# A change to a kernel

A Trainium2 kernel in raw Bass. Each change is traced through the code before it is run; then its result is given, and at the end why.

## The inputs

From the reference program:

~~~python
kernel_name = 'mk_gnn_resnorm_d1_gnn_r8_2b60a8'
~~~

The reference program's inputs, by name, type and shape:

~~~text
x: float32 [1250, 512]
src: int32 [40000]
dst: int32 [40000]
edge_attr_3: float32 [40000, 3]
edge_weight: float32 [40000]
L0_gnn_W1: float32 [128, 128]
L0_gnn_b1: float32 [128]
L0_gnn_W2: float32 [20, 384]
L0_gnn_b2: float32 [384]
L0_gnn_W3: float32 [128, 384]
L0_gnn_b3: float32 [384]
L0_gnn_U: float32 [128, 128]
L0_gnn_V: float32 [128, 128]
L0_gnn_Wu1: float32 [256, 128]
L0_gnn_bu1: float32 [128]
L0_gnn_Wu2: float32 [128, 384]
L0_gnn_bu2: float32 [384]
~~~

## The kernel

This version passes the check below. Parts that the changes do not touch are left out, as marked.

~~~python
from contextlib import ExitStack
import concourse.bass as bass
from concourse import mybir
import numpy as np
F32 = mybir.dt.float32
F32R = mybir.dt.float32r
BF16 = mybir.dt.bfloat16
I32 = mybir.dt.int32
U16 = mybir.dt.uint16
F16 = mybir.dt.float16
ALU = mybir.AluOpType
ACT = mybir.ActivationFunctionType
AX = mybir.AxisListType
P = 128
R_CUT = 1.4415
N_RBF = 20
EPS = 1e-5
MAGIC = 1.5 * 2.0 ** 23
TWO_PI = float(np.nextafter(np.float32(2 * np.pi), np.float32(0)))
TJ = 4
GE = TJ * P
SPAN = 32
GROUP = 6
WIDE = 8
SLOT_PAIRS = 8
STAGES = 4
KEY_STEP = 4096
QUAD = 4
PIECE_PAIRS = 20
CELL = 84
WINDOW = 64
STACK_BUFS = 4
EARLY_BLOCKS = 8
MARGIN = 500
SCRATCH = 20736
SIDE = 9328
HIGH_AT = 256
REST_AT = 1280
STAT_AT = 2560
FILTER_BANKS = 3
TABLES = 6
WORK_TABLES = 4
def build(nc, x, src, dst, ea, ew, W1, b1, W2, b2, W3, b3, U, V, Wu1, bu1, Wu2, bu2, out):
    N, D = x.shape
    E = src.shape[0]
    C = W1.shape[0]
    C3 = 3 * C
    TW = C3 + 2 * C
    NW = -(-N // P)
    NFULL = N // P
    NTAIL = N - NFULL * P
    NT = -(-E // P)
    NGF = E // GE
    ETAIL = E - NGF * GE
    GR = 81
    NPAD = NW * P
    THIRDS = ((0, 512), (512, 1024), (1024, NPAD))
    WINDOWS = ((0, 4), (4, 8), (8, NW))
    PAIRS = -(-NT // 2)
    QUADS = -(-PAIRS // 2)
    PIECES = -(-PAIRS // PIECE_PAIRS)
    PIECE_TILES = 2 * PIECE_PAIRS
    PIECE_QUADS = PIECE_TILES // QUAD
    GP = GROUP // 2
    NG = -(-PAIRS // GP)
    LG = PAIRS // GP
    NCOL = GR * TJ
    LAST_BASE = N
    TCOL = N + SPAN
    EXTRA = -(-N // SPAN)
    TABLE_STEPS = 10
    FIRST_SPLITS = 2
    FAR = 2.0 ** 20
    KEYS = NW * SPAN
    ZB = 21
    SUM_ROWS = P * ZB * 256 // C
    THIRD = -(-NPAD // 3)
    SUMMED_BY = [-(-((w + 1) * P * E // N + MARGIN) // (GROUP * P)) for w in range(EARLY_BLOCKS)]
    FIRST_SLOT = [GP * n + 8 + (GP * n) % 2 for n in SUMMED_BY]
# ... lines 80 to 82 left out
    node_table = nc.dram_tensor("node_table", (NPAD, TW), F32, kind="Internal").ap()
    sum_rows = nc.dram_tensor("sum_rows", (SUM_ROWS, C), F32, kind="Internal").ap()
    sum_nodes = sum_rows.rearrange("(n k) c -> n k c", k=4)
    with ExitStack() as ctx:
        def sb(name, shape, dt=F32):
            return ctx.enter_context(nc.sbuf_tensor(name, shape, dt))
        def sem(name):
            return ctx.enter_context(nc.semaphore(name))
        psum = ctx.enter_context(nc.psum_tensor("psum", [P, 8, 512], F32))
        bank = [psum[:, i, :] for i in range(8)]
        class Region:
            def __init__(self, ap, width):
                self.ap, self.width, self.at = ap, width, 0
            def cut(self, width, dt=F32, rows=P):
                words = width if dt in (F32, I32) else -(-width // 2)
                a = self.ap[0:rows, self.at:self.at + words]
                self.at += words
                assert self.at <= self.width
                if dt in (BF16, F16, U16):
                    return a.bitcast(dt)[:, 0:width]
                return a if dt == F32 else a.bitcast(dt)
        def next_at():
            return -(-nc.sbuf_base // 32) * 32
# ... lines 106 to 110 left out
        def rounded(name, shape, at):
            return nc.alloc_sbuf_tensor_at(name, [P] + shape, F32R, offset=at)
        def regions():
            return (Region(scratch, SCRATCH), Region(work, NW * D + 2 * TJ * TW), Region(side, SIDE))
# ... lines 115 to 183 left out
        STARTS = r_rad.at
# ... lines 185 to 216 left out
        stacks = r_rad.cut(STACK_BUFS * QUAD * P, BF16).rearrange("p (b t e) -> p b t e", b=STACK_BUFS, t=QUAD)
        LOOP_AT = max(STARTS, NW * D)
# ... lines 219 to 242 left out
        S = {n: sem(n) for n in names}
# ... lines 244 to 246 left out
        B = {n: sem(n) for n in block_names}
# ... lines 248 to 251 left out
        L = {n: sem(n) for n in loop_names}
        gathered = [sem(f"gathered{s}") for s in range(SLOT_PAIRS)]
        EARLY_BANKS = (7, 0, 1, 2, 3, 6)
        LATE_BANKS = (4, 5, 7, 0)
        EARLY = len(EARLY_BANKS)
        def out_bank(d):
            return EARLY_BANKS[d] if d < EARLY else LATE_BANKS[d - EARLY]
        def block_bank(w):
            return bank[7] if w < EARLY_BLOCKS else bank[4 + w - EARLY_BLOCKS]
        def kept(bufs, w):
            return bufs[int(w == EARLY_BLOCKS)]
        def before(w):
            return {0: None, EARLY_BLOCKS: None, EARLY_BLOCKS + 1: EARLY_BLOCKS - 1}.get(w, w - 1)
        def at_slots(offset):
            return {f + offset: w for w, f in enumerate(FIRST_SLOT)}
        def high_part(w):
            return update_high[:, w + 7 if w < EARLY_BLOCKS else w - EARLY_BLOCKS, :]
        def group_of(pair):
            return min(pair // GP, LG - 1)
        def pairs_by(n):
            return PAIRS if n == LG - 1 else GP * (n + 1)
        def through(n, b, of=2):
            return (n + of - 1 - b) // of
        def filter_bank(w):
            return bank[5 + w % FILTER_BANKS]
        def piece_slots(k):
            first = [s for s in range(PIECE_PAIRS) if s % 2 == 0]
            return {(first if p == 1 else [s for s in range(PIECE_PAIRS * (p - 1) - 5, PAIRS) if s % GP == 0])[k]: p
                    for p in range(1, PIECES)}
        def after(slots):
            return {s + 1: p for s, p in slots.items()}
        def piece_cells(p, k, n=1):
            return cells[:, p % 2, :, k * N_RBF:(k + n) * N_RBF]
        def high_half(p, k):
            halves = cells[:, p % 2].bitcast(BF16).rearrange("p t (e h) -> p t e h", h=2)
            return halves[:, :, k * N_RBF:(k + 1) * N_RBF, 1]
        def passes_needed(eng):
            eng.wait_ge(S["ranges_set"], 1)
            return eng.value_load(rounds[0:1, 0:1], min_val=0, max_val=1)
        def next_pass(eng, r):
            eng.sem_inc(S["pass_done"], 1)
            eng.wait_ge(S["pass_go"], r + 1)
            eng.sem_inc(S["pass_begun"], 1)
        def again(eng):
            eng.wait_ge(B["update_made"], 2 * EARLY_BLOCKS)
            eng.sem_inc(S["again_ready"], 1)
            eng.wait_ge(S["again_go"], 1)
            eng.sem_inc(S["again_begun"], 1)
        block = ctx.enter_context(nc.Block())
        @block.sync
        def _(sp):
            def load_rows(a, b_, width, done):
                sp.dma_start(a[0:NGF, :], b_[0:NGF * GE * width].rearrange("(g f) -> g f", f=GE * width)).then_inc(done, 16)
                sp.dma_start(a[NGF:NGF + 1, 0:ETAIL * width],
                             b_[NGF * GE * width:E * width].rearrange("(g f) -> g f", g=1)).then_inc(done, 16)
            def on_rows(b_, rows_):
                return b_.rearrange("(a f) -> a f", a=1).to_broadcast((rows_, C3))
# ... lines 309 to 328 left out
            def nodes_of(n):
                sp.reg_load(at_reg, base_i[0:1, n:n + 1])
                at = sp.snap(at_reg, min_val=0, max_val=LAST_BASE)
                return sum_nodes[bass.ds(at, SPAN), :, :]
            def block_sums(w):
                return sum_nodes[w * P:(w + 1) * P, :, :].rearrange("p k c -> p (k c)")
            def read_sums(w):
                if w >= 2:
                    sp.wait_ge(B["x1_made"], 2 * (w - 2) + 2)
                sp.dma_start(x1[:, w, :], block_sums(w)).then_inc(sums_in[w % 2], 16)
            def store_sums(first):
                for n in range(LG):
                    into = nodes_of(n)
# ... lines 342 to 352 left out
            def load_weights():
                sp.dma_start(wu1[:, :, :], Wu1.rearrange("(k p) f -> p k f", p=P)).then_inc(S["ld_weights"], 16)
                sp.dma_start(bu1c[:, :], bu1.rearrange("(p a) -> p a", a=1)).then_inc(S["ld_weights"], 16)
                sp.wait_ge(S["filter_made"], NW)
                sp.dma_start(wu2[:, :], Wu2).then_inc(S["ld_weights"], 16)
# ... lines 358 to 360 left out
            with sp.If(more == 1):
                with sp.Fori(0, EXTRA) as r:
# ... lines 363 to 375 left out
                    for name in ("angle_made", "turn_near", "turn_made", "sin_made", "wave_made", "wave_copied", "less_high_made",
                                 "low_made"):
                        sp.wait_ge(L[name], PIECES)
                    sp.wait_ge(L["stack_turned"], QUADS)
                    sp.wait_ge(L["stack_taken"], QUADS)
                    sp.wait_ge(L["copied"], LG)
                    sp.wait_ge(L["combined"], LG)
# ... lines 383 to 395 left out
                for name in block_names:
                    sp.wait_ge(B[name], EARLY_BLOCKS * (2 if name in ("x1_made", "update_made") else 1))
                for name in block_names:
                    sp.sem_clear(B[name])
# ... lines 400 to 416 left out
        def _(pool):
# ... lines 418 to 436 left out
            def split_bias(lo, hi, at):
                f, high_, less = bias_f[:, lo:hi], bias_high[:, lo:hi], bias_less[:, lo:hi]
                for k in range(2):
                    g.tensor_copy(high_, f).then_inc(S["bias_step"], 1)
                    pool.wait_ge(S["bias_step"], at + 3 * k + 1)
                    g.tensor_scalar(less, high_, level[0:3, k:k + 1], None, ALU.mult).then_inc(S["bias_step"], 1)
                    pool.wait_ge(S["bias_step"], at + 3 * k + 2)
                    g.tensor_tensor(f, f, less, ALU.subtract).then_inc(S["bias_step"], 1)
                    pool.wait_ge(S["bias_step"], at + 3 * k + 3)
                g.tensor_copy(bias_parts[:, lo:hi], f).then_inc(S["bias_made"], 1)
# ... lines 447 to 454 left out
            def then(ins):
                pool_steps[0] += 1
                ins.then_inc(S["pool_step"], 1)
                pool.wait_ge(S["pool_step"], pool_steps[0])
            from_ = [0] + SUMMED_BY + [NG]
            for w in range(EARLY_BLOCKS + 1):
                g.memset(need_f[:, from_[w]:from_[w + 1]], float(w * P + SPAN - 1 if w else 0)).then_inc(S["need_set"], 1)
            pool_steps = [0]
            pool.wait_ge(S["pool_const"], 6)
# ... lines 464 to 477 left out
            def row_range(out_, spare, lo, hi):
                then(g.tensor_scalar(out_, row_f, lo - 0.5, None, ALU.is_ge))
                then(g.tensor_scalar(spare, row_f, hi - 0.5, None, ALU.is_ge))
                then(g.tensor_tensor(out_, out_, spare, ALU.subtract))
# ... lines 482 to 493 left out
            def gather(i):
                if i >= SLOT_PAIRS:
                    pool.wait_ge(L["summed"], i - SLOT_PAIRS + 1)
                for j in range(2):
                    g.indirect_dma_start(
                        out=rows[i % SLOT_PAIRS][:, j, :], out_offset=None, in_=node_table,
                        in_offset=bass.IndirectOffsetOnAxis(ap=src_c[:, 2 * i + j:2 * i + j + 1], axis=0)
                    ).then_inc(gathered[i % SLOT_PAIRS], 16)
# ... lines 502 to 507 left out
            def split(w, again=0):
                pool.wait_ge(S["update_hi"], again + w + 1)
                g.tensor_tensor(update_low[:, w, :], x1[:, w, :], high_part(w).bitcast(F32), ALU.subtract
                                ).then_inc(S["update_split"], 1)
# ... lines 512 to 525 left out
        def _(act):
            a = nc.scalar
            def load_x(lo, hi, done):
                a.dma_start(x_in[:, 0:NFULL, lo:hi], x[0:NFULL * P, lo:hi].rearrange("(w p) f -> p w f", p=P)).then_inc(done, 16)
                a.dma_start(x_in[0:NTAIL, NFULL, lo:hi], x[NFULL * P:N, lo:hi]).then_inc(done, 16)
# ... lines 531 to 539 left out
            def take_attr(c):
                act.wait_ge(S["edges_turned"], 3 + c)
                a.copy(ea_c[:, c].rearrange("p (g j) -> p j g", j=TJ),
                       bank[(2, 3, 4)[c]][:, 0:NCOL].rearrange("p (j g) -> p j g", j=TJ)).then_inc(S["attr_taken"], 1)
            def take_filter(w):
                b = w % TABLES
                act.wait_ge(S["filter_made"], w + 1)
                if w >= TABLES:
                    act.wait_ge(table_stored[b], 16 * (w // TABLES))
                a.copy(table_out[b][:, C3:TW], filter_bank(w)[:, C:C3]).then_inc(S["table_rest_made"], 1)
            def store_table(w):
                act.wait_ge(S["table_vec_made"], w + 1)
                act.wait_ge(S["table_rest_made"], w + 1)
                a.dma_start(node_table[w * P:(w + 1) * P, :], table_out[w % TABLES]).then_inc(table_stored[w % TABLES], 16)
            def sine(p):
                act.wait_ge(L["turn_made"], p + 1)
                a.activation(piece_cells(p, 1), piece_cells(p, 1), ACT.Sin, scale=TWO_PI).then_inc(L["sin_made"], 1)
            def copy_wave(p):
                act.wait_ge(L["wave_made"], p + 1)
                if p >= 2:
                    act.wait_ge(L["stack_turned"], PIECE_QUADS * (p - 1))
                a.copy(piece_cells(p, 3), piece_cells(p, 1)).then_inc(L["wave_copied"], 1)
            def take_stack(q):
                act.wait_ge(L["stack_turned"], q + 1)
                if q >= STACK_BUFS:
                    act.wait_ge(L["basis_made"], 2 * (q - STACK_BUFS) + 2)
                a.copy(stacks[:, q % STACK_BUFS].rearrange("p t e -> p (t e)"), bank[7]).then_inc(L["stack_taken"], 1)
            words, spans = NW * TCOL // 2, 5
            def zero_counts(k):
                act.wait_ge(S["edges_turned"], 5)
                act.wait_ge(S["span_made"], 2)
                lo, hi = k * words // spans, (k + 1) * words // spans
                a.copy(work[:, lo:hi], zeros_bf[:, 0:1].to_broadcast((P, hi - lo))).then_inc(S["counts_zeroed"], 1)
            take_filter(0)
            act.wait_ge(S["cos_in"], 1)
            act.wait_ge(S["half_pi_set"], 1)
            a.activation(cut_c, cut_c, ACT.Sin, bias=half_pi[:, :], scale=-float(np.pi / R_CUT)).then_inc(S["cos_done"], 1)
            act.wait_ge(S["ld_edges"], 16 * 6)
            a.copy(src_f, src_i).then_inc(S["edges_float"], 1)
            a.copy(dst_f, dst_i).then_inc(S["edges_float"], 1)
            for w in range(1, 3):
                take_filter(w)
# ... lines 582 to 598 left out
            act.wait_ge(S["tables_made"], 5)
            def key_offsets(i):
                b = i % 2
                if i >= 2:
                    act.wait_ge(L["key_hot_made"], i - 1)
                for j in range(2):
                    t = 2 * i + j
                    a.activation(key_off[:, b, j, :], key_no[:, :], ACT.Abs, bias=less_key[:, t:t + 1]
                                 ).then_inc(L["key_off_made"], 1)
            def key_hots(i):
                n, b = group_of(i), i % 2
                t = 2 * (i - GP * n)
                act.wait_ge(L["key_off_made"], 2 * i + 2)
                if n >= 2:
                    act.wait_ge(L["counted"], n - 1)
                a.activation(key_hot[:, n % 2, t:t + 2, :], key_off[:, b, :, :], ACT.Relu, bias=one_f[:, :], scale=-1.0
                             ).then_inc(L["key_hot_made"], 1)
            def take_sums(n):
                act.wait_ge(L["summed"], pairs_by(n))
                a.copy(total[:, :], bank[4 + n % 2]).then_inc(L["copied"], 1)
            def take_total(n):
                act.wait_ge(L["combined"], n + 1)
                if n >= STAGES:
                    act.wait_ge(L["stored"], 64 * (n - STAGES + 1))
                a.copy(stage[:, n % STAGES, :], bank[4 + n % 2][:, 0:C]).then_inc(L["sums_taken"], 1)
            sine_at, copy_at = after(piece_slots(2)), after(piece_slots(3))
            def take_x1T(w):
                act.wait_ge(B["x1T_turned"], w + 1)
                if before(w) is not None:
                    act.wait_ge(B["z1_made"], before(w) + 1)
                    act.wait_ge(B["update_made"], 2 * before(w) + 2)
                a.copy(kept(x1T, w), block_bank(w)).then_inc(B["x1T_taken"], 1)
            def take_u(w):
                act.wait_ge(B["u_made"], w + 1)
                if before(w) is not None:
                    act.wait_ge(B["update_made"], 2 * before(w) + 2)
                a.copy(kept(vu, w), block_bank(w)[:, 0:C3]).then_inc(B["u_taken"], 1)
            def take_v(w):
                act.wait_ge(B["v_made"], w + 1)
                act.wait_ge(B["residual_made"], w + 1)
                a.activation(kept(x1_new, w)[:, 0:C3], block_bank(w)[:, 0:C3], ACT.Square).then_inc(B["v_squared"], 1)
                a.copy(kept(vv, w), block_bank(w)[:, 0:C3]).then_inc(B["v_taken"], 1)
            def root(w):
                act.wait_ge(B["norm_turned"], w + 1)
                if before(w) is not None:
                    act.wait_ge(B["z1_made"], before(w) + 1)
                a.activation(kept(nT, w), block_bank(w)[:, 0:C], ACT.Sqrt, bias=least_square[:, :]).then_inc(B["norm_made"], 1)
            def silu(w):
                act.wait_ge(B["z1_made"], w + 1)
                if before(w) is not None:
                    act.wait_ge(B["gate_made"], before(w) + 1)
                a.activation(kept(h1T, w), block_bank(w)[:, 0:C], ACT.Silu, bias=bu1c[:, :]).then_inc(B["h1_made"], 1)
            def take_gates(w):
                act.wait_ge(B["gate_made"], w + 1)
                a.copy(kept(x1T, w)[:, C:C3].rearrange("p (b c) -> p b c", b=2),
                       block_bank(w)[:, 0:C3].rearrange("p (b c) -> p b c", b=3)[:, 0:3:2, :]).then_inc(B["gate_taken"], 1)
            block_steps = [(take_x1T, at_slots(2)), (take_u, at_slots(4)), (take_v, at_slots(6)), (root, at_slots(8)),
                           (silu, at_slots(10)), (take_gates, at_slots(12))]
            def high(w):
                act.wait_ge(B["update_made"], 2 * w + 2)
                a.copy(high_part(w), x1[:, w, :]).then_inc(S["update_hi"], 1)
            def key_pass(first):
                if not first:
                    sine(0)
                    copy_wave(0)
                for q in range(3):
                    take_stack(q)
                for i in range(PAIRS + 1):
                    if i < PAIRS:
                        key_offsets(i)
                    if i:
                        key_hots(i - 1)
                    if i % 2 and (i + 5) // 2 < QUADS:
                        take_stack((i + 5) // 2)
                    if first:
                        for step, slots in block_steps:
                            if i in slots:
                                step(slots[i])
                    if i >= GP and i % GP == 0:
                        take_sums(i // GP - 1)
                    if i >= GP + 2 and (i - GP - 2) % GP == 0:
                        take_total((i - GP - 2) // GP)
                    if i in sine_at:
                        sine(sine_at[i])
                    if i in copy_at:
# ... lines 684 to 698 left out
            def ending(again):
# ... lines 700 to 702 left out
                act.wait_ge(L["basis_made"], PAIRS)
                act.wait_ge(L["stack_turned"], QUADS)
                def split_counts(w):
                    a.activation(counts_r[:, w, :], counts[:, w, 0:NPAD], ACT.Relu, accum_out=degrees[:, w:w + 1]
                                 ).then_inc(S["counts_split"], 1)
# ... lines 708 to 724 left out
                def deviation(w):
                    act.wait_ge(S["ln_mean"], w + 1)
                    a.activation(stat[:, w, 9:10], stat[:, w, 7:8], ACT.Sqrt, bias=eps_c[:, :]).then_inc(S["std_made"], 1)
                def scaled_rows(w):
                    act.wait_ge(S["ln_shift"], w + 1)
                    a.activation(xw[:, w, :], xw[:, w, :], ACT.Identity, bias=stat[:, w, 11:12], scale=stat[:, w, 10:11]
                                 ).then_inc(S["y_made"], 1)
# ... lines 732 to 738 left out
            with act.Else():
                with act.Fori(0, EXTRA) as r:
                    act.wait_ge(L["counts_taken"], LG)
                    act.wait_ge(L["combined"], LG)
                    a.copy(total[:, :], zeros_bf[:, 0:1].to_broadcast((P, 4 * C))).then_inc(S["carry_zeroed"], 1)
                    next_pass(act, r)
                    key_pass(False)
# ... lines 746 to 751 left out
        def _(dve):
            v = nc.vector
            steps = [0]
            def then(ins):
                steps[0] += 1
                ins.then_inc(S["dve_step"], 1)
                dve.wait_ge(S["dve_step"], steps[0])
# ... lines 759 to 768 left out
            def columns(ap):
                return ap.rearrange("p (g j) -> p j g", j=TJ)
            def turned(i, rows_=P):
                return bank[i][0:rows_, 0:NCOL].rearrange("p (j g) -> p j g", j=TJ)
            def by_group(ap):
                return ap[:, 0:NG * GROUP].rearrange("p (n i) -> p n i", i=GROUP)
            dve.wait_ge(S["r_turned"], 1)
            v.tensor_copy(columns(r_c[:, :]), turned(4)).then_inc(S["r_taken"], 1)
            dve.wait_ge(S["r_taken"], 1)
            v.tensor_scalar(cut_c, r_c[:, :], R_CUT, None, ALU.min).then_inc(S["cos_in"], 1)
            for c, (lo, hi) in enumerate(THIRDS):
                dve.wait_ge(S["s_turned"], c + 1)
                v.tensor_copy(sT[:, lo:hi], bank[5 + c][:, 0:hi - lo]).then_inc(S["s_taken"], 1)
            def table_vec(w):
                b = w % TABLES
                dve.wait_ge(S["ld_v"], 32)
                dve.wait_ge(S["table_rest_made"], w + 1)
                if w >= TABLES:
                    dve.wait_ge(table_stored[b], 16 * (w // TABLES))
                v.tensor_tensor(table_out[b][:, 0:C3].rearrange("p (k c) -> p k c", k=3),
                                x_in[:, w, 0:C3].rearrange("p (c k) -> p k c", k=3),
                                filter_bank(w)[:, 0:C].unsqueeze(1).to_broadcast((P, 3, C)),
                                ALU.mult).then_inc(S["table_vec_made"], 1)
            then(v.reciprocal(coef_c[:, :], r_c[:, :]))
            def per_edge(ap, p):
                return ap[:, p * PIECE_TILES:(p + 1) * PIECE_TILES].unsqueeze(2).to_broadcast((P, PIECE_TILES, N_RBF))
            def angles(p):
                if p >= 2:
                    dve.wait_ge(L["stack_turned"], PIECE_QUADS * (p - 1))
                    dve.wait_ge(L["wave_copied"], p - 1)
                v.tensor_tensor(piece_cells(p, 1), per_edge(r_c, p),
                                harmonic[:, :].unsqueeze(1).to_broadcast((P, PIECE_TILES, N_RBF)), ALU.mult
                                ).then_inc(L["angle_made"], 1)
            def near(p):
                dve.wait_ge(L["angle_made"], p + 1)
                v.tensor_scalar(piece_cells(p, 2), piece_cells(p, 1), MAGIC, MAGIC, ALU.add, ALU.subtract
                                ).then_inc(L["turn_near"], 1)
            def remainder(p):
                dve.wait_ge(L["turn_near"], p + 1)
                v.tensor_tensor(piece_cells(p, 1), piece_cells(p, 1), piece_cells(p, 2), ALU.subtract
                                ).then_inc(L["turn_made"], 1)
            def scaled(p):
                dve.wait_ge(L["sin_made"], p + 1)
                v.tensor_tensor(piece_cells(p, 1), piece_cells(p, 1), per_edge(coef_c, p), ALU.mult
                                ).then_inc(L["wave_made"], 1)
            def less_high(p):
                dve.wait_ge(L["wave_made"], p + 1)
                v.tensor_tensor(piece_cells(p, 2), piece_cells(p, 1), high_half(p, 1), ALU.subtract
                                ).then_inc(L["less_high_made"], 1)
            def low_part(p):
                dve.wait_ge(L["less_high_made"], p + 1)
                v.tensor_tensor(piece_cells(p, 0), piece_cells(p, 2), high_half(p, 2), ALU.subtract
                                ).then_inc(L["low_made"], 1)
            dve.wait_ge(S["edges_float"], 2)
            then(v.tensor_copy(dst_hi_f, dst_hi_i))
            v.tensor_reduce(most[:, :], dst_f.rearrange("g (j f) -> g j f", j=TJ), AX.X, ALU.max).then_inc(S["span_made"], 1)
            v.tensor_reduce(least[:, :], dst_hi_f.rearrange("g (j f) -> g j f", j=TJ), AX.X, ALU.min).then_inc(S["span_made"], 1)
            table_vec(0)
            dve.wait_ge(S["edges_turned"], 2)
# ... lines 828 to 844 left out
            then(v.memset(lower[1], 2.0 * NPAD))
            v.tensor_reduce(lower[0][:, 0:NG], by_group(lows), AX.X, ALU.min).then_inc(S["dve_step"], 1)
            steps[0] += 1
            then(v.tensor_reduce(top_f[:, 0:NG], by_group(highs), AX.X, ALU.max))
# ... lines 849 to 879 left out
            def edge_tables(step, n):
                v.tensor_tensor(by_group(rel_c), by_group(dst_c), base_b[:, :].unsqueeze(2).to_broadcast((P, NG, GROUP)),
                                ALU.subtract).then_inc(step, 1)
                v.tensor_tensor(step_b[:, 1:NG], base_b[:, 1:NG], base_b[:, 0:NG - 1], ALU.subtract).then_inc(step, 1)
                v.tensor_copy(base_i[:, :], base_b[0:1, :]).then_inc(step, 1)
                dve.wait_ge(step, n + 3)
                v.scalar_tensor_tensor(out=less_key[:, 0:NG * GROUP], in0=sh_c[:, 0:NG * GROUP], scalar=-float(KEY_STEP),
                                       in1=rel_c[:, 0:NG * GROUP], op0=ALU.mult, op1=ALU.subtract).then_inc(step, 1)
                v.tensor_tensor(shift, lane_diff[:, :].unsqueeze(1).to_broadcast((P, NG, SPAN)),
                                step_b[:, :].unsqueeze(2).to_broadcast((P, NG, SPAN)), ALU.is_equal).then_inc(step, 1)
                dve.wait_ge(step, n + 5)
# ... lines 891 to 895 left out
            def tiles_of(n):
                return slice(GROUP * n, 2 * pairs_by(n))
            def receiver_hots(n):
                t, b = tiles_of(n), n % 2
                T = t.stop - t.start
                if n >= 2:
                    dve.wait_ge(L["summed"], pairs_by(n - 2))
                v.tensor_tensor(hot[:, b, 0:T, 0, :], node_no[:, 0:SPAN].unsqueeze(1).to_broadcast((P, T, SPAN)),
                                rel_c[:, t].unsqueeze(2).to_broadcast((P, T, SPAN)), ALU.is_equal).then_inc(L["hot_made"], 1)
                dve.wait_ge(L["hot_made"], 2 * n + 1)
                v.tensor_tensor(hot[:, b, 0:T, 1:4, :], hot[:, b, 0:T, 0:1, :].to_broadcast((P, T, 3, SPAN)),
                                ea_c[:, :, t].rearrange("p k j -> p j k").unsqueeze(3).to_broadcast((P, T, 3, SPAN)),
                                ALU.mult).then_inc(L["hot_made"], 1)
            def sender_hots(n):
                t, b = tiles_of(n), n % 2
                T = t.stop - t.start
                if n >= 2:
                    dve.wait_ge(L["counted"], n - 1)
                v.tensor_tensor(src_hot[:, b, :, 0:T], node_wide[:, :, 0:T],
                                slow_c[:, t].unsqueeze(1).to_broadcast((P, P, T)), ALU.is_equal).then_inc(L["src_hot_made"], 1)
            def messages(i, rows_in):
                s, q = i % SLOT_PAIRS, slice(2 * (i % 2), 2 * (i % 2) + 2)
                if rows_in is None:
                    dve.wait_ge(gathered[s], 32 * (i // SLOT_PAIRS + 1))
                else:
                    dve.reg_add(rows_in[s], rows_in[s], 32)
                    dve.wait_ge(gathered[s], dve.snap(rows_in[s]))
                dve.wait_ge(L["basis_made"], i + 1)
                v.tensor_tensor(rows[s][:, :, C3:TW], rows[s][:, :, C3:TW], psum[:, q, C:C3], ALU.mult
                                ).then_inc(L["products_made"], 1)
                vec = rows[s][:, :, 0:C3].rearrange("p j (k c) -> p j k c", k=3)
                v.tensor_tensor(vec, vec, psum[:, q, 0:C].unsqueeze(2).to_broadcast((P, 2, 3, C)), ALU.mult
                                ).then_inc(L["products_made"], 1)
            base_reg = dve.alloc_register("first_node_of_group")
            def add_counts(n):
                dve.reg_load(base_reg, base_i[0:1, n:n + 1])
                at = dve.snap(base_reg, min_val=0, max_val=LAST_BASE)
                dve.wait_ge(L["counted"], n + 1)
                if n:
                    dve.wait_ge(L["counts_taken"], n)
                into = counts[:, :, bass.ds(at, SPAN)]
                v.tensor_tensor(into, into, bank[6][:, 0:KEYS].rearrange("p (s d) -> p s d", s=NW), ALU.add
                                ).then_inc(L["counts_taken"], 1)
            def new_x1(w):
                dve.wait_ge(sums_in[w % 2], 16 * (w // 2 + 1))
                if before(w) is not None:
                    dve.wait_ge(B["dot_made"], before(w) + 1)
                    dve.wait_ge(B["x1T_turned"], before(w) + 1)
                new = kept(x1_new, w)
                v.tensor_tensor(new[:, 0:C3].rearrange("p (c k) -> p k c", k=3),
                                xw[:, w, 0:C3].rearrange("p (c k) -> p k c", k=3),
                                x1[:, w, 0:C3].rearrange("p (k c) -> p k c", k=3), ALU.add).then_inc(B["x1_made"], 1)
                v.tensor_tensor(new[:, C3:D], xw[:, w, C3:D], x1[:, w, C3:D], ALU.add).then_inc(B["x1_made"], 1)
            def residual(w):
                dve.wait_ge(B["x1_made"], 2 * w + 2)
                v.tensor_tensor(xw[:, w, :], xw[:, w, :], kept(x1_new, w), ALU.add).then_inc(B["residual_made"], 1)
            def products(w):
                dve.wait_ge(B["u_taken"], w + 1)
                dve.wait_ge(B["v_taken"], w + 1)
                dve.wait_ge(B["norm_turned"], w + 1)
                v.tensor_tensor(kept(x1_new, w)[:, 0:C3], kept(vu, w), kept(vv, w), ALU.mult).then_inc(B["prod_made"], 1)
            def dots(w):
                dve.wait_ge(B["prod_made"], w + 1)
                v.tensor_reduce(kept(x1T, w)[:, 0:C], kept(x1_new, w)[:, 0:C3].rearrange("p (c k) -> p c k", k=3), AX.X, ALU.add
                                ).then_inc(B["dot_made"], 1)
            def update(w):
                dot, first, third = (kept(x1T, w)[:, k * C:(k + 1) * C] for k in range(3))
                dve.wait_ge(B["gate_taken"], w + 1)
                dve.wait_ge(B["dot_made"], w + 1)
                v.tensor_tensor(dot, dot, first, ALU.mult).then_inc(B["dot_scaled"], 1)
                dve.wait_ge(B["x1_made"], 2 * w + 2)
                v.tensor_tensor(x1[:, w, 0:C3].rearrange("p (c k) -> p c k", k=3),
                                kept(vu, w).rearrange("p (c k) -> p c k", k=3),
                                first.unsqueeze(2).to_broadcast((P, C, 3)), ALU.mult).then_inc(B["update_made"], 1)
                dve.wait_ge(B["dot_scaled"], w + 1)
                v.tensor_tensor(x1[:, w, C3:D], dot, third, ALU.add).then_inc(B["update_made"], 1)
            block_steps = [(new_x1, at_slots(0)), (residual, at_slots(1)), (products, at_slots(9)), (dots, at_slots(10)), (update, at_slots(13))]
            steps_at = [(angles, piece_slots(0)), (near, piece_slots(1)), (remainder, piece_slots(2)),
                        (scaled, piece_slots(3)), (less_high, piece_slots(4)), (low_part, piece_slots(5))]
            def message_pass(rows_in=None):
                if rows_in is not None:
                    angles(0)
                    near(0)
                    remainder(0)
                scaled(0)
                less_high(0)
                low_part(0)
                receiver_hots(0)
                for i in range(PAIRS):
                    messages(i, rows_in)
                    n = i // GP
                    if i % GP == 1 and n >= 2:
                        add_counts(n - 2)
                    if i % GP == 1 and n < LG:
                        sender_hots(n)
                    if i % GP == 2 and n + 1 < LG:
                        receiver_hots(n + 1)
                    for step, slots in steps_at:
                        if i in slots:
                            step(slots[i])
                    if rows_in is None:
                        for step, slots in reversed(block_steps):
                            if i in slots:
                                step(slots[i])
                for n in range((PAIRS - 2) // GP - 1, LG):
                    add_counts(n)
            more = passes_needed(dve)
            dve.wait_ge(S["uv_made"], 1)
            v.tensor_copy(u_uv[:, 1, :], bank[3][:, 0:C]).then_inc(S["uv_set"], 1)
            dve.wait_ge(S["counts_zeroed"], 5)
            dve.wait_ge(S["uv_set"], 1)
            message_pass()
            rows_in = [dve.alloc_register(f"rows_in_slot{s}") for s in range(SLOT_PAIRS)]
            for s, reg in enumerate(rows_in):
                dve.reg_mov(reg, 32 * through(PAIRS, s, SLOT_PAIRS))
            def ending():
                dve.wait_ge(L["basis_made"], PAIRS)
                dve.wait_ge(L["counts_taken"], LG)
                dve.wait_ge(L["stack_turned"], QUADS)
                dve.wait_ge(L["summed"], PAIRS)
                def both(step):
                    for w in range(EARLY_BLOCKS, NW):
                        step(w)
# ... lines 1019 to 1029 left out
                def rest_of(d):
                    v.tensor_tensor(rest[:, :, :], counts[:, :, d * P:(d + 1) * P],
                                    counts_r[:, :, d * P:(d + 1) * P].bitcast(F32), ALU.subtract).then_inc(S["rest_made"], 1)
                def scale(w):
                    dve.wait_ge(S["std_made"], w + 1)
                    v.reciprocal(stat[:, w, 10:11], stat[:, w, 9:10]).then_inc(S["ln_scale"], 1)
                def offset(w):
                    dve.wait_ge(S["ln_scale"], w + 1)
                    v.scalar_tensor_tensor(out=stat[:, w, 11:12], in0=stat[:, w, 6:7], scalar=-1.0, in1=stat[:, w, 10:11],
                                           op0=ALU.mult, op1=ALU.mult).then_inc(S["ln_shift"], 1)
# ... lines 1040 to 1096 left out
        def _(pe):
# ... lines 1098 to 1101 left out
            for j in range(TJ):
                last = turn_(bank[4][:, j * GR:(j + 1) * GR], r_r[:, j * P:(j + 1) * P], ident[0:GR, 0:GR])
            last.then_inc(S["r_turned"], 1)
            pe.wait_ge(S["ld_s"], 32)
            for c in range(3):
                for i in range(4 * c, min(NW, 4 * c + 4)):
                    last = turn_(bank[5 + c][:, (i % 4) * P:(i % 4 + 1) * P], x_in[:, i, C3:D], ident[:, :])
                last.then_inc(S["s_turned"], 1)
            pe.wait_ge(S["ld_table_weights"], 48)
            for c, (lo, hi) in enumerate(THIRDS):
                pe.wait_ge(S["s_taken"], c + 1)
                mm(bank[5 + c][:, 0:hi - lo], w1[:, :], sT[:, lo:hi], start=True, stop=True).then_inc(S["z_made"], 1)
            def filter_of(w):
                pe.wait_ge(S["h_made"], min(3, max(w, w // 4) + 1))
                if w >= FILTER_BANKS:
                    pe.wait_ge(S["table_vec_made"], w - FILTER_BANKS + 1)
                mm(filter_bank(w)[:, 0:C3], hT[:, w * P:(w + 1) * P], w3[:, :], start=True, stop=False)
                mm(filter_bank(w)[:, 0:C3], ones_bf[:, 0:P], bias_parts[:, 0:C3], start=False, stop=True).then_inc(S["filter_made"], 1)
            pe.wait_ge(S["bias_made"], 1)
            pe.wait_ge(S["dve_const"], 4)
# ... lines 1122 to 1126 left out
            for i, a in enumerate((dst_f, src_f, ea_k[:, :, 0], ea_k[:, :, 1], ea_k[:, :, 2])):
                for j in range(TJ):
                    last = turn_(bank[i][:, j * GR:(j + 1) * GR], a[:, j * P:(j + 1) * P], ident[0:GR, 0:GR])
                last.then_inc(S["edges_turned"], 1)
            for w in range(2, 4):
                filter_of(w)
            pe.wait_ge(S["span_made"], 2)
            pe.wait_ge(S["edges_taken"], 3)
            for i, a in enumerate((least, most)):
                for j in range(TJ):
                    last = turn_(bank[i][0:1, j * GR:(j + 1) * GR], a[:, j:j + 1], ident[0:GR, 0:GR])
            last.then_inc(S["span_turned"], 1)
            for w in range(4, 7):
                filter_of(w)
            pe.wait_ge(S["base_made"], 1)
            mm(bank[0][:, 0:NG], ones_row, base_f, start=True, stop=True).then_inc(S["base_spread"], 1)
            for w in range(7, NW):
                filter_of(w)
            pe.wait_ge(S["attr_taken"], 3)
            pe.wait_ge(S["ld_uv"], 32)
            turn_(bank[2][:, 0:C], u_uv[:, 0, :], ident[:, :]).then_inc(S["uv_turned"], 1)
            pe.wait_ge(S["uv_taken"], 1)
            mm(bank[3][:, 0:C], uT, v_sb[:, :], start=True, stop=True).then_inc(S["uv_made"], 1)
            pe.wait_ge(S["w2_made"], 1)
            def window(t, h):
                halves = cells[:, (t // PIECE_TILES) % 2].bitcast(BF16).rearrange("p t (e h) -> p t e h", h=2)
                return halves[:, t % PIECE_TILES, h * N_RBF:h * N_RBF + WINDOW, 1]
            def turn_stack(q, read_first=None):
                if q % PIECE_QUADS == 0:
                    pe.wait_ge(L["low_made"], q // PIECE_QUADS + 1)
                    pe.wait_ge(L["wave_copied"], q // PIECE_QUADS + 1)
                if q:
                    pe.wait_ge(L["stack_taken"], q)
                if read_first is not None:
                    k, w = read_first
                    for name, n in taken_by[k]:
                        pe.wait_ge(B[name], n * (w + 1))
                for j in range(QUAD):
                    for h in range(2):
                        last = mm(bank[7][h * WINDOW:(h + 1) * WINDOW, j * P:(j + 1) * P], window(QUAD * q + j, h),
                                  ident_bf[:, :], start=True, stop=True)
                last.then_inc(L["stack_turned"], 1)
            def basis(i):
                pe.wait_ge(L["stack_taken"], i // 2 + 1)
                for j in range(2):
                    last = mm(bank[2 * (i % 2) + j][:, 0:C3], stacks[:, (i // 2) % STACK_BUFS, 2 * (i % 2) + j, :], w2s[:, :],
                              start=True, stop=True)
                last.then_inc(L["basis_made"], 1)
            def count(n, tiles):
                if tiles.start == 0:
                    pe.wait_ge(L["src_hot_made"], n + 1)
                    if n:
                        pe.wait_ge(L["counts_taken"], n)
                pe.wait_ge(L["key_hot_made"], GP * n + tiles.stop // 2)
                for t in tiles:
                    last = mm(bank[6][:, 0:KEYS], src_hot[:, n % 2, :, t], key_hot[:, n % 2, t, :],
                              start=t == 0, stop=True, skip_group_check=True)
                if tiles.stop == 2 * pairs_by(n) - GROUP * n:
                    last.then_inc(L["counted"], 1)
            def carry(n):
                if n:
                    pe.wait_ge(L["copied"], n)
                for k, part in enumerate((2, 3, 0, 1)):
                    mm(bank[4 + n % 2][part * SPAN:(part + 1) * SPAN, k * C:(k + 1) * C], shift[:, n, :],
                       total[:, k * C:(k + 1) * C], start=False, stop=True, skip_group_check=True)
            def add_up(i):
                n, b, s = group_of(i), 4 + group_of(i) % 2, i % SLOT_PAIRS
                first, t = i == GP * n, 2 * (i - GP * n)
                pe.wait_ge(L["hot_made"], 2 * n + 2)
                if first and n >= 2:
                    pe.wait_ge(L["sums_taken"], n - 1)
                for j in range(2):
                    mm(bank[b][j * SPAN:(j + 1) * SPAN, :], hot[:, n % 2, t + j, 0, :], rows[s][:, j, 0:4 * C],
                       start=first, stop=True, skip_group_check=True)
                if i == GP * n + 1:
                    carry(n)
                for k in range(3):
                    for j in range(2):
                        last = mm(bank[b][(2 + j) * SPAN:(3 + j) * SPAN, k * C:(k + 1) * C], hot[:, n % 2, t + j, 1 + k, :],
                                  rows[s][:, j, 4 * C:5 * C], start=first and k == 0, stop=True, skip_group_check=True)
                last.then_inc(L["summed"], 1)
            def combine(n):
                pe.wait_ge(L["copied"], n + 1)
                for k in range(4):
                    last = mm(bank[4 + n % 2][k * SPAN:(k + 1) * SPAN, 0:C], stack[:, :], total[:, k * C:(k + 1) * C],
                              start=True, stop=True, skip_group_check=True)
                last.then_inc(L["combined"], 1)
            def turn_x1(w):
                pe.wait_ge(B["x1_made"], 2 * w + 2)
                for i in range(4):
                    last = turn_(block_bank(w)[:, i * P:(i + 1) * P], kept(x1_new, w)[:, i * P:(i + 1) * P], ident[:, :])
                last.then_inc(B["x1T_turned"], 1)
            def vectors(w, h, done):
                for i in range(3):
                    last = mm(block_bank(w)[:, i * C:(i + 1) * C], kept(x1T, w)[:, i * C:(i + 1) * C], u_uv[:, h, :],
                              start=True, stop=True)
                last.then_inc(done, 1)
            def make_u(w):
                pe.wait_ge(B["x1T_taken"], w + 1)
                vectors(w, 0, B["u_made"])
            def make_v(w):
                pe.wait_ge(B["u_taken"], w + 1)
                vectors(w, 1, B["v_made"])
            def turn_norms(w):
                pe.wait_ge(B["v_squared"], w + 1)
                pe.wait_ge(B["v_taken"], w + 1)
                squares = kept(x1_new, w)[:, 0:C3].rearrange("p (c k) -> p k c", k=3)
                for k in range(3):
                    last = mm(block_bank(w)[:, 0:C], squares[:, k, :], ident[:, :], start=k == 0, stop=k == 2)
                last.then_inc(B["norm_turned"], 1)
            def middle(w):
                pe.wait_ge(B["norm_made"], w + 1)
                mm(block_bank(w)[:, 0:C], wu1[:, 1, :], kept(x1T, w)[:, C3:D], start=True, stop=False)
                mm(block_bank(w)[:, 0:C], wu1[:, 0, :], kept(nT, w), start=False, stop=True).then_inc(B["z1_made"], 1)
            def gate(w):
                pe.wait_ge(B["h1_made"], w + 1)
                mm(block_bank(w)[:, 0:C3], kept(h1T, w), wu2[:, :], start=True, stop=False)
                mm(block_bank(w)[:, 0:C3], ones_bf[:, 0:P], bias_parts[:, C3:2 * C3], start=False, stop=True
                   ).then_inc(B["gate_made"], 1)
            block_steps = [turn_x1, make_u, make_v, turn_norms, middle, gate]
            step_at = {f + after_: (k, w) for w, f in enumerate(FIRST_SLOT) for k, after_ in enumerate((1, 3, 5, 7, 9, 11))}
            taken_by = [[("x1T_taken", 1)], [("u_taken", 1)], [("v_squared", 1), ("v_taken", 1)], [("norm_made", 1)],
                        [("h1_made", 1)], [("gate_taken", 1)]]
            def sum_pass(first):
                for b in range(4, 6):
                    mm(bank[b], zeros_bf[:, 0:P], zeros_bf[:, :], start=True, stop=True)
                turn_stack(0)
                turn_stack(1)
                turn_stack(2)
                basis(0)
                basis(1)
                for i in range(PAIRS):
                    pe.wait_ge(L["products_made"], 2 * i + 2)
                    if i + 2 < PAIRS:
                        basis(i + 2)
                    add_up(i)
                    if i >= GP and i == GP * group_of(i) + 1:
                        combine(group_of(i) - 1)
                    if i >= GP and i % GP == 1:
                        count(i // GP - 1, range(0, 2))
                    if i >= GP and i % GP == 2:
                        count(i // GP - 1, range(2, GROUP))
                    if i % 2 == 0 and i // 2 + 3 < QUADS:
                        turn_stack(i // 2 + 3, step_at.get(i - 1) if first else None)
                    if first and i in step_at:
                        k, w = step_at[i]
                        pe.wait_ge(L["stack_taken"], min(i // 2 + 4, QUADS))
                        block_steps[k](w)
                rest_tiles = 2 * PAIRS - GROUP * (LG - 1)
                count(LG - 1, range(0, rest_tiles - 2))
                combine(LG - 1)
                count(LG - 1, range(rest_tiles - 2, rest_tiles))
            pe.wait_ge(S["table_vec_made"], NW)
            pe.wait_ge(S["base_taken"], 1)
            pe.wait_ge(S["carry_zeroed"], 1)
            pe.wait_ge(S["uv_set"], 1)
            pe.wait_ge(S["cells_set"], 1)
            pe.wait_ge(S["ld_weights"], 48)
            pe.wait_ge(S["bias_made"], 2)
            more = passes_needed(pe)
            sum_pass(True)
            def ending(again):
                pe.wait_ge(L["counts_taken"], LG)
                pe.wait_ge(L["products_made"], 2 * PAIRS)
                pe.wait_ge(L["stack_taken"], QUADS)
                pe.wait_ge(B["update_made"], 2 * EARLY_BLOCKS)
                def second_messages(d, s, counted=None):
                    n = P if s < NFULL else NTAIL
                    edges = (counts_r[:, s, d * P:(d + 1) * P] if counted is None else counted[:, s, :])[0:n]
                    for k, part in enumerate((high_part(s), update_low[:, s, :])):
                        last = mm(bank[out_bank(d)], edges, part[0:n], start=(counted is None and s == 0 and k == 0),
                                  stop=(counted is None and s == NW - 1 and k == 1))
                    return last
                def rest_and_last(d):
                    with pe.If(many_edges == 1):
                        pe.wait_ge(S["rest_made"], d + 1)
                        for s in range(NW):
                            second_messages(d, s, rest)
                    second_messages(d, NW - 1).then_inc(S["window_done"], 1)
                def both(step):
                    for w in range(EARLY_BLOCKS, NW):
                        step(w)
# ... lines 1309 to 1319 left out
                pe.wait_ge(S["flags_made"], 1)
                mm(bank[5][0:1, 0:NW], one_f[:, :], flags, start=True, stop=True).then_inc(S["flags_summed"], 1)
                for s in range(EARLY_BLOCKS):
                    second_messages(EARLY, s)
# ... lines 1324 to 1335 left out
            with pe.Else():
# ... lines 1337 to 1342 left out
                again(pe)
                pe.wait_ge(L["stack_taken"], QUADS)
                for w in range(EARLY_BLOCKS):
                    if w:
# ... lines 1347 to 1350 left out
_INS = ['x', 'src', 'dst', 'edge_attr_3', 'edge_weight', 'L0_gnn_W1', 'L0_gnn_b1', 'L0_gnn_W2', 'L0_gnn_b2',
        'L0_gnn_W3', 'L0_gnn_b3', 'L0_gnn_U', 'L0_gnn_V', 'L0_gnn_Wu1', 'L0_gnn_bu1', 'L0_gnn_Wu2', 'L0_gnn_bu2']
def kernel(**inputs):
# ... lines 1354 to 1357 left out
    for name in _INS:
        a = np.ascontiguousarray(inputs[name])
        arrays[f"in_{name}"] = a
        args.append(nc.dram_tensor(f"in_{name}", a.shape, mybir.dt.from_np(a.dtype), kind="ExternalInput").ap())
    out = nc.dram_tensor("out", inputs["x"].shape, F32, kind="ExternalOutput").ap()
# ... lines 1363 to 1366 left out
~~~

## The check

Each version is built for the chip and then run in the instruction-level simulator with its race detector on. The run must end, and the outputs must be finite and agree with the reference within bounds. A version can fail by a data race, a semaphore race, a deadlock, NaN or inf, wrong values, a read of memory that it has not written, or a refusal by the build. The simulator fills memory that was never written with NaN and refuses most reads of bytes that still belong to an earlier tile.

## Change 1, to the kernel above

~~~diff
--- before.py
+++ after.py
@@ -563,7 +563,7 @@
                 act.wait_ge(L["stack_turned"], q + 1)
                 if q >= STACK_BUFS:
                     act.wait_ge(L["basis_made"], 2 * (q - STACK_BUFS) + 2)
-                a.copy(stacks[:, q % STACK_BUFS].rearrange("p t e -> p (t e)"), bank[7]).then_inc(L["stack_taken"], 1)
+                a.copy(stacks[:, q % STACK_BUFS], psum[:, 0:QUAD, C3:C3 + P]).then_inc(L["stack_taken"], 1)
             words, spans = NW * TCOL // 2, 5
             def zero_counts(k):
                 act.wait_ge(S["edges_turned"], 5)
@@ -1151,19 +1151,15 @@
             def window(t, h):
                 halves = cells[:, (t // PIECE_TILES) % 2].bitcast(BF16).rearrange("p t (e h) -> p t e h", h=2)
                 return halves[:, t % PIECE_TILES, h * N_RBF:h * N_RBF + WINDOW, 1]
-            def turn_stack(q, read_first=None):
+            def turn_stack(q):
                 if q % PIECE_QUADS == 0:
                     pe.wait_ge(L["low_made"], q // PIECE_QUADS + 1)
                     pe.wait_ge(L["wave_copied"], q // PIECE_QUADS + 1)
                 if q:
                     pe.wait_ge(L["stack_taken"], q)
-                if read_first is not None:
-                    k, w = read_first
-                    for name, n in taken_by[k]:
-                        pe.wait_ge(B[name], n * (w + 1))
                 for j in range(QUAD):
                     for h in range(2):
-                        last = mm(bank[7][h * WINDOW:(h + 1) * WINDOW, j * P:(j + 1) * P], window(QUAD * q + j, h),
+                        last = mm(bank[j][h * WINDOW:(h + 1) * WINDOW, C3:C3 + P], window(QUAD * q + j, h),
                                   ident_bf[:, :], start=True, stop=True)
                 last.then_inc(L["stack_turned"], 1)
             def basis(i):
@@ -1213,6 +1209,8 @@
                 last.then_inc(L["combined"], 1)
             def turn_x1(w):
                 pe.wait_ge(B["x1_made"], 2 * w + 2)
+                if before(w) is not None:
+                    pe.wait_ge(B["gate_taken"], before(w) + 1)
                 for i in range(4):
                     last = turn_(block_bank(w)[:, i * P:(i + 1) * P], kept(x1_new, w)[:, i * P:(i + 1) * P], ident[:, :])
                 last.then_inc(B["x1T_turned"], 1)
@@ -1245,8 +1243,6 @@
                    ).then_inc(B["gate_made"], 1)
             block_steps = [turn_x1, make_u, make_v, turn_norms, middle, gate]
             step_at = {f + after_: (k, w) for w, f in enumerate(FIRST_SLOT) for k, after_ in enumerate((1, 3, 5, 7, 9, 11))}
-            taken_by = [[("x1T_taken", 1)], [("u_taken", 1)], [("v_squared", 1), ("v_taken", 1)], [("norm_made", 1)],
-                        [("h1_made", 1)], [("gate_taken", 1)]]
             def sum_pass(first):
                 for b in range(4, 6):
                     mm(bank[b], zeros_bf[:, 0:P], zeros_bf[:, :], start=True, stop=True)
@@ -1267,10 +1263,9 @@
                     if i >= GP and i % GP == 2:
                         count(i // GP - 1, range(2, GROUP))
                     if i % 2 == 0 and i // 2 + 3 < QUADS:
-                        turn_stack(i // 2 + 3, step_at.get(i - 1) if first else None)
+                        turn_stack(i // 2 + 3)
                     if first and i in step_at:
                         k, w = step_at[i]
-                        pe.wait_ge(L["stack_taken"], min(i // 2 + 4, QUADS))
                         block_steps[k](w)
                 rest_tiles = 2 * PAIRS - GROUP * (LG - 1)
                 count(LG - 1, range(0, rest_tiles - 2))
~~~

### Trace

1. Hunks, in order.
- `take_stack`: the ACT source moves from `bank[7]` to `psum[:, 0:QUAD, C3:C3 + P]`, which is the last columns of banks 0..3. The destination slot of `stacks` is written as 3-D.
- `turn_stack`: the `read_first` parameter and its waits go. The matmul outputs move from `bank[7]` to `bank[j]`, columns C3:C3+P, j = 0..3.
- `turn_x1`: adds a wait on `B["gate_taken"]` for `before(w)`.
- `taken_by` is removed.
- `sum_pass`: the `turn_stack` argument is dropped, and so is the `stack_taken` wait before a block step.

2. Shapes and legality. `turn_x1` turns four P-wide pieces of an x1 row and `middle` reads `x1T[:, C3:D]`, so D = 512, C = 128 and C3 = 384. Columns 384:512 are the last 128 fp32 words of a 512-word bank, so each output stays in one bank. The outputs land on partitions 0:64 and 64:128, as before. The ACT source is [128, 4, 128], and `stacks[:, q % STACK_BUFS]` is [p, t, e] = [128, 4, 128] in BF16. ScalarE may read PSUM, and the destination is in SBUF. Order is kept: t = j in both. `basis` reads tile `2 * (i % 2) + j` of the slot, which holds the same bytes as before. Shapes are sound.

3. Do the start flags harm `basis`? Both `turn_stack` and `basis` use `start=True, stop=True` with one matmul per output. The Trainium skill's PSUM page says a first matmul clears the written bits of the bank by quadrant but leaves the data. `basis` results in columns 0:384 are never accumulated onto afterwards, so clearing their bits does not change what DVE reads. Values survive.

4. Bank 7 without the removed waits. It now serves only block steps in the loop. `make_u` waits for `x1T_taken`, `make_v` for `u_taken`, `turn_norms` for `v_squared` and `v_taken`, `middle` for `norm_made`, and `gate` for `h1_made`. The next block's `turn_x1` has no such wait of its own, and the added line `pe.wait_ge(B["gate_taken"], before(w) + 1)` supplies it. For w = 0, `before` gives None; bank 7's earlier user was `filter_bank(w)` with w % 3 = 2. `pe.wait_ge(S["table_vec_made"], NW)` covers it, since `table_vec` itself waits for `table_rest_made`. For w = 8, `block_bank` is bank 4, which this change does not alter. Bank 7 holds.

5. Can the added wait deadlock? `gate(w)` is issued at slot f+11 and ACT runs `take_gates(w)` at f+12. For w = 0 to 6 the old PE code waited for the same `gate_taken` in the `turn_stack` at i = f+12, since i − 1 = f+11 is in `step_at` and f is even. The new wait comes no earlier than that one, at the next block's f+1. No cycle from here. `take_stack` for q ≥ 4 still waits for `basis_made` of 2(q−4)+2, which for q = 4 is 2. PE issues `basis(0)` and `basis(1)` before the loop. That chain also moves.

6. First use of banks 0..3 by `turn_stack(0)`. Bank 3's reader is the copy that increments `uv_set`, and PE waits for `uv_set`. Bank 0's base spread is covered by `base_taken`. Bank 2's turned U is covered by the earlier `uv_taken` wait, and PE waited for `attr_taken` of 3 before that. The reader of bank 1's span turn is in omitted lines, but PE's `base_made` and `base_taken` waits come after it in the data flow. Nothing is found at entry.

7. Prologue of `sum_pass`, by hand. `turn_stack(0)` writes banks 0..3 and `stack_turned` becomes 1. `turn_stack(1)` waits for `stack_taken` ≥ 1, and `stack_turned` becomes 2. `turn_stack(2)` waits for `stack_taken` ≥ 2, and `stack_turned` becomes 3. ACT's `take_stack(2)` waits for 3 and then reads banks 0..3 on all partitions. PE's next instruction is `basis(0)`, whose wait is `pe.wait_ge(L["stack_taken"], i // 2 + 1)`, i.e. ≥ 1, already met. It writes `bank[0][:, 0:C3]` and `bank[1][:, 0:C3]`.

Does anything order this write with the ACT read? ACT's read increments `stack_taken` to 3, which `basis(0)` and `basis(1)` do not await. `basis(1)` also waits for ≥ 1 only, and writes banks 2 and 3. The columns differ (0:384 against 384:512), so no byte is shared. The banks and all four quadrants are shared. The PSUM page states that TensorE writing and ScalarE reading one bank and quadrant at the same time is a collision, even at disjoint columns, and that guarding must be by bank. In the old code the ACT read was in bank 7, apart from `basis`.

8. Middle trip, i = 10. PE waits for `products_made` ≥ 22, so DVE is done with `messages(10)` in banks 0 and 1. `basis(11)` was issued at i = 9, so DVE may now be in `messages(11)`, reading `psum[:, 2:4, ...]`. PE then runs `basis(12)`, `add_up(10)` and `turn_stack(8)`. The last writes banks 0..3, with only `stack_taken` ≥ 8 awaited. Banks 2 and 3 are being read by DVE for pair 11, and `products_made` of 24 is not awaited until i = 11. Banks 0 and 1 may likewise be read for pair 12 once `basis_made` is 13. So a PE write and a DVE read of one bank are unordered.

9. Same trip, ACT against DVE. `take_stack(8)` waits for `stack_turned` ≥ 9 and `basis_made` ≥ 10, then reads banks 0..3. DVE's `messages(11)` and `messages(12)` read banks 2, 3 and 0, 1 with no wait on `stack_taken`. The page counts ScalarE-read with VectorE-read as a collision too. At i = 11, PE's `basis(13)` waits for `stack_taken` ≥ 7, so it may also write banks 2 and 3 under the read of quad 8.

10. Last trips and the ending. The final quad still increments `stack_taken` to QUADS, and PE's `ending` waits for it before reusing banks. The DVE ending waits for `stack_turned` of QUADS. The partly omitted `ending` does not alter the finding.

11. Weighing. Values, shapes, flags and bank 7 ordering all close. The pass rests on banks 0..3 being shared by three engines, and only byte-disjointness separates them. The earliest exposed pair is `basis(0)` writing banks 0 and 1 against `take_stack(2)` reading them, back to back after the same `stack_turned` increment. Pairs of the same kind recur through the loop. The forecast is a PSUM bank conflict, reported as a data race. The remaining doubt is whether the detector judges by bank or by bytes.

Verdict before the run: it fails with a data race (chance of passing: 10 in 100).

### Result

The version failed with a data race.

~~~text
PsumBankConflict: PSUM bank conflict (core 0): Activation READ(psum) and the earlier PE WRITE(psum) both use PSUM bank 0, partitions 0-31, and nothing orders them: the earlier instruction is PE instruction #95 and engine Activation is only synchronized with PE instructions through #94.
Prior Instruction I-13653 :  PE Matmult wait:S[stack_taken]>=1 out=[dt.float32@psum_set:[[4096, 128], [1, 384]]] in=[dt.bfloat16@w2s_set:[[384, 128], [1, 384]], dt.bfloat16@scratch_set+39360:[[41472, 128], [1, 128]]] start_tensor_calc=True stop_tensor_calc=True tile_size=(128, 128) tile_position=(0, 0) 
Current Instruction I-5378 : ACT TensorCopy wait:S[stack_turned]>=3 out=[dt.bfloat16@scratch_set+40384:[[41472, 128], [1, 512]]] in=[dt.float32@psum_set+384:[[4096, 128], [512, 4], [1, 128]]]  update:S[stack_taken]++1
~~~

## Trying a fix

Step 7 found it: PE #95 is `basis(0)`, awaiting only `stack_taken` 1, against `take_stack(2)` in bank 0. Steps 8 and 9 name the DVE pairs. `turn_stack` must wait for every issued basis to be read, then for ACT's copy.

~~~diff
--- before.py
+++ after.py
@@ -1156,6 +1156,6 @@
                     pe.wait_ge(L["low_made"], q // PIECE_QUADS + 1)
                     pe.wait_ge(L["wave_copied"], q // PIECE_QUADS + 1)
-                if q:
-                    pe.wait_ge(L["stack_taken"], q)
+                if q >= 3:
+                    pe.wait_ge(L["products_made"], 4 * q - 6)
                 for j in range(QUAD):
                     for h in range(2):
@@ -1163,4 +1163,5 @@
                                   ident_bf[:, :], start=True, stop=True)
                 last.then_inc(L["stack_turned"], 1)
+                pe.wait_ge(L["stack_taken"], q + 1)
             def basis(i):
                 pe.wait_ge(L["stack_taken"], i // 2 + 1)
~~~

At trip i = 2q - 6 the bases through i + 2 are issued, so 4q - 6 products empty banks 0 to 3 of DVE reads. The closing wait puts ACT's copy before the next basis, hence before DVE's next read. The risk is deadlock: DVE must finish trip i + 1 while PE stands at i. The printed waits there need PE only through i - 1, but left-out waits could hide a cycle or another fault. Chance of passing: 85 in 100.

The patched version passed the check.

The patch cures the fault and keeps the stack in the spare columns. It gives up overlap: issued bases are read before a turn, and PE then awaits ACT's copy. The try's account of the deadlock risk stops at trip i + 1: the awaited `messages(i + 2)`, the first step of DVE's trip i + 2, also needs `basis(i + 2)`, which PE issues in trip i before the turn. Neither wait was tested alone, and the patched version was not run on a chip.

## Why change 1 failed

Ordering between two engines in PSUM goes by bank and 32-partition quadrant, not by bytes. The message and the Trainium skill's page on PSUM agree on it. Before the change the stack lay in `bank[7]`, a bank that `basis` never writes, so the early `stack_taken` wait in `basis` had only to protect the slot of `stacks` that it reads. That page measured a TensorE write against a ScalarE read as `PSUM_COLLISION`, disjoint columns included, with wrong reads. A chip would be harmed whenever the two overlap; this kernel was not run there.

The trace in hindsight. Step 7 decided it and names the very pair in the message. The result settles the closing doubt: the detector judges by bank. Step 6 rests on left-out lines for the readers of `base_spread` in bank 0 and `span_turned` in bank 1. The further pairs of steps 8 and 9 were not reported, since the first conflict ended the run; by the code they hold. In the patched version `turn_stack(8)` waits for 26 products, which covers `messages(11)` and `messages(12)`, and its closing wait for `stack_taken` 9 puts ACT's copy before `basis(13)`. The pass agrees with that.

To carry over. When a change moves a PSUM tile into the unused columns of banks that other work uses, check every pair of engines on each bank and quadrant for a semaphore that orders them, the prologue included; disjoint columns do not protect.
